# First attention layer: loading of the split Q/K operand rows with fewer DMAs, a channel order interleaved by head to match, and start-up fills moved to GpSimd

A Trainium2 kernel in raw Bass, reviewed for correctness before it was run.

## The reference

~~~python
import numpy as np
import jax
import jax.numpy as jnp
def _softmax(x, axis=-1):
    return jax.nn.softmax(x, axis=axis)
def _gelu(x):
    return jax.nn.gelu(x, approximate=True)
def _silu(x):
    return jax.nn.silu(x)
def _sigmoid(x):
    return jax.nn.sigmoid(x)
def _layernorm(x, axis=-1, eps=1e-05):
    m = jnp.mean(x, axis=axis, keepdims=True)
    v = jnp.var(x, axis=axis, keepdims=True)
    return (x - m) / jnp.sqrt(v + eps)
def _scatter_add(tgt, idx, src, axis=0):
    return tgt.at[idx].add(src)
def _segment_sum(src, seg, n):
    return jax.ops.segment_sum(src, seg, n)
kernel_name = 'mk_seq_preln_d2_jaxref_r8_a40d96'
def setup_inputs(seed: int=0):
    np.random.seed(seed)
    _w = jnp.asarray
    def _L0_attn_setup():
        import jax, jax.numpy as jnp
        import numpy as np
        D = 128
        H = 16
        HD = D // H
        EPS = 1e-06
        def _rmsnorm(x, w):
            xf = x.astype(jnp.float32)
            var = jnp.mean(xf * xf, axis=-1, keepdims=True)
            return (w * (xf * jax.lax.rsqrt(var + EPS))).astype(x.dtype)
        key = jax.random.key(seed)
        ks = jax.random.split(key, 10)
        B, N = (2, 256)
        s = 0.02
        return {'x': jax.random.normal(ks[0], (B, N, D), jnp.float32), 'Wq': jax.random.normal(ks[1], (D, D + H), jnp.float32) * s, 'bq': jnp.zeros((D + H,), jnp.float32), 'Wk': jax.random.normal(ks[2], (D, D), jnp.float32) * s, 'bk': jnp.zeros((D,), jnp.float32), 'Wv': jax.random.normal(ks[3], (D, D), jnp.float32) * s, 'bv': jnp.zeros((D,), jnp.float32), 'Wo': jax.random.normal(ks[4], (D, D), jnp.float32) * s, 'bo': jnp.zeros((D,), jnp.float32), 'qn_w': jnp.ones((HD,), jnp.float32), 'kn_w': jnp.ones((HD,), jnp.float32)}
    _L0_attn_in = _L0_attn_setup()
    def _L0_ffn_setup():
        import jax, jax.numpy as jnp
        import numpy as np
        from jax import lax
        T, B, I, M, O = (32, 64, 128, 128, 128)
        def _xavier(key, shape):
            fan_out, fan_in = shape
            limit = float(np.sqrt(6.0 / (fan_in + fan_out)))
            return jax.random.uniform(key, shape, jnp.float32, -limit, limit)
        key = jax.random.key(seed)
        ks = jax.random.split(key, 9)
        x = jax.random.normal(ks[0], (T, B, I), jnp.float32)
        return {'x': x, 'wf': _xavier(ks[1], (M, I)), 'uf': _xavier(ks[2], (M, M)), 'bf': jnp.zeros((M,), jnp.float32), 'wi': _xavier(ks[3], (M, I)), 'ui': _xavier(ks[4], (M, M)), 'bi': jnp.zeros((M,), jnp.float32), 'wc': _xavier(ks[5], (M, I)), 'uc': _xavier(ks[6], (M, M)), 'bc': jnp.zeros((M,), jnp.float32), 'wo': _xavier(ks[7], (O, I)), 'uo': _xavier(ks[8], (O, M)), 'bo': jnp.zeros((O,), jnp.float32), 'in_c': jnp.zeros((M,), jnp.float32)}
    _L0_ffn_in = _L0_ffn_setup()
    def _L1_attn_setup():
        import jax, jax.numpy as jnp
        import numpy as np
        B, N, D = (4, 256, 128)
        H = 8
        DK = D // H
        DV = D // H
        DF = 2 * DK
        CHUNK = 64
        RMS_EPS = 1e-05
        def _hedgehog(x, w, b):
            y = jnp.einsum('bhnd,ed->bhne', x, w) + b
            return jnp.concatenate([jnp.exp(y), jnp.exp(-y)], axis=-1)
        def _fused_chunk_linear_attn(q, k, v):
            b, h, n, df = q.shape
            dv = v.shape[-1]
            nc = n // CHUNK
            def to_chunks(t):
                d = t.shape[-1]
                return t.reshape(b, h, nc, CHUNK, d).transpose(2, 0, 1, 3, 4)
            qc, kc, vc = (to_chunks(q), to_chunks(k), to_chunks(v))
            mask = jnp.tril(jnp.ones((CHUNK, CHUNK), dtype=bool))
            def step(S, inp):
                qi, ki, vi = inp
                attn = jnp.einsum('bhcd,bhed->bhce', qi, ki)
                attn = jnp.where(mask, attn, 0.0)
                intra = jnp.einsum('bhce,bhev->bhcv', attn, vi)
                inter = jnp.einsum('bhcd,bhdv->bhcv', qi, S)
                S = S + jnp.einsum('bhcd,bhcv->bhdv', ki, vi)
                return (S, intra + inter)
            S0 = jnp.zeros((b, h, df, dv), dtype=q.dtype)
            _, oc = jax.lax.scan(step, S0, (qc, kc, vc))
            return oc.transpose(1, 2, 0, 3, 4).reshape(b, h, n, dv)
        key = jax.random.key(seed)
        ks = jax.random.split(key, 10)
        s = D ** (-0.5)
        x = jax.random.normal(ks[0], (B, N, D), dtype=jnp.float32)
        Wq = jax.random.normal(ks[1], (D, D), dtype=jnp.float32) * s
        Wk = jax.random.normal(ks[2], (D, D), dtype=jnp.float32) * s
        Wv = jax.random.normal(ks[3], (D, D), dtype=jnp.float32) * s
        Wo = jax.random.normal(ks[4], (D, D), dtype=jnp.float32) * s
        eye = jnp.eye(DK, dtype=jnp.float32)
        fmq_w = eye + 0.02 * jax.random.normal(ks[5], (DK, DK), dtype=jnp.float32)
        fmq_b = 0.02 * jax.random.normal(ks[6], (DK,), dtype=jnp.float32)
        fmk_w = eye + 0.02 * jax.random.normal(ks[7], (DK, DK), dtype=jnp.float32)
        fmk_b = 0.02 * jax.random.normal(ks[8], (DK,), dtype=jnp.float32)
        rms_w = 1.0 + 0.1 * jax.random.normal(ks[9], (DV,), dtype=jnp.float32)
        return {'x': x, 'Wq': Wq, 'Wk': Wk, 'Wv': Wv, 'Wo': Wo, 'fmq_w': fmq_w, 'fmq_b': fmq_b, 'fmk_w': fmk_w, 'fmk_b': fmk_b, 'rms_w': rms_w}
    _L1_attn_in = _L1_attn_setup()
    def _L1_ffn_setup():
        import jax, jax.numpy as jnp
        import numpy as np
        TOP_K = 2
        key = jax.random.key(seed)
        ks = jax.random.split(key, 6)
        B, L, D, E, F = (2, 256, 128, 8, 512)
        x = jax.random.normal(ks[0], (B, L, D), dtype=jnp.float32)
        Wg = jax.random.normal(ks[1], (D, E), dtype=jnp.float32) * D ** (-0.5)
        W1 = jax.random.normal(ks[2], (E, D, F), dtype=jnp.float32) * D ** (-0.5)
        b1 = jnp.zeros((E, F), dtype=jnp.float32)
        W2 = jax.random.normal(ks[3], (E, F, D), dtype=jnp.float32) * F ** (-0.5)
        b2 = jnp.zeros((E, D), dtype=jnp.float32)
        return {'x': x, 'Wg': Wg, 'W1': W1, 'b1': b1, 'W2': W2, 'b2': b2}
    _L1_ffn_in = _L1_ffn_setup()
    _d = {'L0_attn_x': _L0_attn_in['x'], 'L0_attn_Wq': _L0_attn_in['Wq'], 'L0_attn_bq': _L0_attn_in['bq'], 'L0_attn_Wk': _L0_attn_in['Wk'], 'L0_attn_bk': _L0_attn_in['bk'], 'L0_attn_Wv': _L0_attn_in['Wv'], 'L0_attn_bv': _L0_attn_in['bv'], 'L0_attn_Wo': _L0_attn_in['Wo'], 'L0_attn_bo': _L0_attn_in['bo'], 'L0_attn_qn_w': _L0_attn_in['qn_w'], 'L0_attn_kn_w': _L0_attn_in['kn_w'], 'L0_ffn_wf': _L0_ffn_in['wf'], 'L0_ffn_uf': _L0_ffn_in['uf'], 'L0_ffn_bf': _L0_ffn_in['bf'], 'L0_ffn_wi': _L0_ffn_in['wi'], 'L0_ffn_ui': _L0_ffn_in['ui'], 'L0_ffn_bi': _L0_ffn_in['bi'], 'L0_ffn_wc': _L0_ffn_in['wc'], 'L0_ffn_uc': _L0_ffn_in['uc'], 'L0_ffn_bc': _L0_ffn_in['bc'], 'L0_ffn_wo': _L0_ffn_in['wo'], 'L0_ffn_uo': _L0_ffn_in['uo'], 'L0_ffn_bo': _L0_ffn_in['bo'], 'L0_ffn_in_c': _L0_ffn_in['in_c'], 'L1_attn_Wq': _L1_attn_in['Wq'], 'L1_attn_Wk': _L1_attn_in['Wk'], 'L1_attn_Wv': _L1_attn_in['Wv'], 'L1_attn_Wo': _L1_attn_in['Wo'], 'L1_attn_fmq_w': _L1_attn_in['fmq_w'], 'L1_attn_fmq_b': _L1_attn_in['fmq_b'], 'L1_attn_fmk_w': _L1_attn_in['fmk_w'], 'L1_attn_fmk_b': _L1_attn_in['fmk_b'], 'L1_attn_rms_w': _L1_attn_in['rms_w'], 'L1_ffn_Wg': _L1_ffn_in['Wg'], 'L1_ffn_W1': _L1_ffn_in['W1'], 'L1_ffn_b1': _L1_ffn_in['b1'], 'L1_ffn_W2': _L1_ffn_in['W2'], 'L1_ffn_b2': _L1_ffn_in['b2']}
    _x0 = _d['L0_attn_x']
    _d['L0_attn_x'] = jax.random.normal(jax.random.fold_in(jax.random.key(seed), 1), (4, 1024, 128), dtype=_x0.dtype)
    del _x0
    return _d
def reference(L0_attn_x, L0_attn_Wq, L0_attn_bq, L0_attn_Wk, L0_attn_bk, L0_attn_Wv, L0_attn_bv, L0_attn_Wo, L0_attn_bo, L0_attn_qn_w, L0_attn_kn_w, L0_ffn_wf, L0_ffn_uf, L0_ffn_bf, L0_ffn_wi, L0_ffn_ui, L0_ffn_bi, L0_ffn_wc, L0_ffn_uc, L0_ffn_bc, L0_ffn_wo, L0_ffn_uo, L0_ffn_bo, L0_ffn_in_c, L1_attn_Wq, L1_attn_Wk, L1_attn_Wv, L1_attn_Wo, L1_attn_fmq_w, L1_attn_fmq_b, L1_attn_fmk_w, L1_attn_fmk_b, L1_attn_rms_w, L1_ffn_Wg, L1_ffn_W1, L1_ffn_b1, L1_ffn_W2, L1_ffn_b2):
    def _L0_attn_ref(x, Wq, bq, Wk, bk, Wv, bv, Wo, bo, qn_w, kn_w):
        import jax, jax.numpy as jnp
        import numpy as np
        D = 128
        H = 16
        HD = D // H
        EPS = 1e-06
        def _rmsnorm(x, w):
            xf = x.astype(jnp.float32)
            var = jnp.mean(xf * xf, axis=-1, keepdims=True)
            return (w * (xf * jax.lax.rsqrt(var + EPS))).astype(x.dtype)
        B, N, _ = x.shape
        qg = x @ Wq + bq
        Q, gate = (qg[..., :D], qg[..., D:])
        K = x @ Wk + bk
        V = x @ Wv + bv
        Q = Q.reshape(B, N, H, HD).transpose(0, 2, 1, 3)
        K = K.reshape(B, N, H, HD).transpose(0, 2, 1, 3)
        V = V.reshape(B, N, H, HD).transpose(0, 2, 1, 3)
        Q = _rmsnorm(Q, qn_w)
        K = _rmsnorm(K, kn_w)
        scores = jnp.einsum('bhqd,bhkd->bhqk', Q, K) / jnp.sqrt(jnp.float32(HD))
        attn = jax.nn.softmax(scores.astype(jnp.float32), axis=-1).astype(Q.dtype)
        out = jnp.einsum('bhqk,bhkd->bhqd', attn, V)
        out = out.transpose(0, 2, 1, 3)
        out = out * jax.nn.sigmoid(gate)[..., None]
        out = out.reshape(B, N, D)
        return out @ Wo + bo
    def _L0_ffn_ref(x, wf, uf, bf, wi, ui, bi, wc, uc, bc, wo, uo, bo, in_c):
        import jax, jax.numpy as jnp
        import numpy as np
        from jax import lax
        T, B, I, M, O = (32, 64, 128, 128, 128)
        def _xavier(key, shape):
            fan_out, fan_in = shape
            limit = float(np.sqrt(6.0 / (fan_in + fan_out)))
            return jax.random.uniform(key, shape, jnp.float32, -limit, limit)
        batch = x.shape[1]
        c0 = jnp.broadcast_to(in_c, (batch, in_c.shape[0]))
        def step(c, xt):
            ft = jax.nn.sigmoid(xt @ wf.T + c @ uf.T + bf)
            it = jax.nn.sigmoid(xt @ wi.T + c @ ui.T + bi)
            gt = jnp.tanh(xt @ wc.T + c @ uc.T + bc)
            c = ft * c + it * gt
            return (c, None)
        c_final, _ = lax.scan(step, c0, x)
        h = jnp.tanh(jnp.einsum('tbi,oi->tbo', x, wo) + c_final @ uo.T + bo)
        return h
    def _L1_attn_ref(x, Wq, Wk, Wv, Wo, fmq_w, fmq_b, fmk_w, fmk_b, rms_w):
        import jax, jax.numpy as jnp
        import numpy as np
        B, N, D = (4, 256, 128)
        H = 8
        DK = D // H
        DV = D // H
        DF = 2 * DK
        CHUNK = 64
        RMS_EPS = 1e-05
        def _hedgehog(x, w, b):
            y = jnp.einsum('bhnd,ed->bhne', x, w) + b
            return jnp.concatenate([jnp.exp(y), jnp.exp(-y)], axis=-1)
        def _fused_chunk_linear_attn(q, k, v):
            b, h, n, df = q.shape
            dv = v.shape[-1]
            nc = n // CHUNK
            def to_chunks(t):
                d = t.shape[-1]
                return t.reshape(b, h, nc, CHUNK, d).transpose(2, 0, 1, 3, 4)
            qc, kc, vc = (to_chunks(q), to_chunks(k), to_chunks(v))
            mask = jnp.tril(jnp.ones((CHUNK, CHUNK), dtype=bool))
            def step(S, inp):
                qi, ki, vi = inp
                attn = jnp.einsum('bhcd,bhed->bhce', qi, ki)
                attn = jnp.where(mask, attn, 0.0)
                intra = jnp.einsum('bhce,bhev->bhcv', attn, vi)
                inter = jnp.einsum('bhcd,bhdv->bhcv', qi, S)
                S = S + jnp.einsum('bhcd,bhcv->bhdv', ki, vi)
                return (S, intra + inter)
            S0 = jnp.zeros((b, h, df, dv), dtype=q.dtype)
            _, oc = jax.lax.scan(step, S0, (qc, kc, vc))
            return oc.transpose(1, 2, 0, 3, 4).reshape(b, h, n, dv)
        b, n, d = x.shape
        split = lambda t: t.reshape(b, n, H, -1).transpose(0, 2, 1, 3)
        q = split(x @ Wq.T)
        k = split(x @ Wk.T)
        v = split(x @ Wv.T)
        q = _hedgehog(q, fmq_w, fmq_b)
        k = _hedgehog(k, fmk_w, fmk_b)
        scale = q.shape[-1] ** (-0.5)
        o = _fused_chunk_linear_attn(q * scale, k, v)
        o = o * jax.lax.rsqrt(jnp.mean(o * o, axis=-1, keepdims=True) + RMS_EPS) * rms_w
        o = o.transpose(0, 2, 1, 3).reshape(b, n, H * DV)
        return o @ Wo.T
    def _L1_ffn_ref(x, Wg, W1, b1, W2, b2):
        import jax, jax.numpy as jnp
        import numpy as np
        TOP_K = 2
        b, l, d = x.shape
        E = Wg.shape[1]
        xt = x.reshape(b * l, d)
        N = xt.shape[0]
        S = jax.nn.sigmoid(xt @ Wg)
        G, I = jax.lax.top_k(S, TOP_K)
        h = jax.nn.gelu(jnp.einsum('nd,edf->enf', xt, W1) + b1[:, None, :])
        y = jnp.einsum('enf,efd->end', h, W2) + b2[:, None, :]
        combine = jnp.zeros((N, E), dtype=x.dtype).at[jnp.arange(N)[:, None], I].add(G)
        out = jnp.einsum('ne,end->nd', combine, y)
        return out.reshape(b, l, d)
    x = L0_attn_x
    x = x + _L0_attn_ref(_layernorm(x, axis=-1), L0_attn_Wq, L0_attn_bq, L0_attn_Wk, L0_attn_bk, L0_attn_Wv, L0_attn_bv, L0_attn_Wo, L0_attn_bo, L0_attn_qn_w, L0_attn_kn_w)
    x = x + _L0_ffn_ref(_layernorm(x, axis=-1), L0_ffn_wf, L0_ffn_uf, L0_ffn_bf, L0_ffn_wi, L0_ffn_ui, L0_ffn_bi, L0_ffn_wc, L0_ffn_uc, L0_ffn_bc, L0_ffn_wo, L0_ffn_uo, L0_ffn_bo, L0_ffn_in_c)
    x = x + _L1_attn_ref(_layernorm(x, axis=-1), L1_attn_Wq, L1_attn_Wk, L1_attn_Wv, L1_attn_Wo, L1_attn_fmq_w, L1_attn_fmq_b, L1_attn_fmk_w, L1_attn_fmk_b, L1_attn_rms_w)
    x = x + _L1_ffn_ref(_layernorm(x, axis=-1), L1_ffn_Wg, L1_ffn_W1, L1_ffn_b1, L1_ffn_W2, L1_ffn_b2)
    return x
_drawn_inputs = setup_inputs
def setup_inputs(seed=0):
    import zlib
    import numpy as np
    out = dict(_drawn_inputs(seed))
    spreads = {'L0_attn_bq': (0.0, 0.271),
     'L0_attn_bk': (0.0, 2.0),
     'L0_attn_bv': (0.0, 0.1),
     'L0_attn_bo': (0.0, 0.1),
     'L0_attn_qn_w': (1.0, 0.6),
     'L0_attn_kn_w': (1.0, 0.6),
     'L0_ffn_bf': (0.0, 0.1),
     'L0_ffn_bi': (0.0, 0.1),
     'L0_ffn_bc': (0.0, 0.1),
     'L0_ffn_bo': (0.0, 0.1),
     'L0_ffn_in_c': (0.0, 0.1),
     'L1_ffn_b1': (0.0, 0.1),
     'L1_ffn_b2': (0.0, 0.1)}
    factors = {'L0_attn_Wq': 11.565,
     'L0_attn_Wk': 7.733,
     'L1_attn_fmq_b': 3.564,
     'L1_attn_fmk_b': 3.245,
     'L0_attn_Wv': 2.693}
    for name, (base, spread) in spreads.items():
        noise = np.random.default_rng([zlib.crc32(name.encode()), seed]).standard_normal(out[name].shape)
        drawn = base * np.exp(spread * noise) if base else spread * noise
        out[name] = jnp.asarray(drawn.astype(out[name].dtype))
    for name, factor in factors.items():
        out[name] = (out[name] * factor).astype(out[name].dtype)
    return out
~~~

## The kernel before

This version passed the check below.

Parts that the change does not touch are left out, as marked.

~~~python
import math
from contextlib import ExitStack
import concourse.bass as bass
from concourse import mybir
F32 = mybir.dt.float32
BF16 = mybir.dt.bfloat16
I32 = mybir.dt.int32
ALU = mybir.AluOpType
ACT = mybir.ActivationFunctionType
AX_X = mybir.AxisListType.X
AX_XY = mybir.AxisListType.XY
P = 128
D = 128
B, N = 4, 1024
TB = N // P
NT = B * TB
HT = TB // 2
HN = N // 2
LN_EPS = 1e-5
H0, HD = 16, 8
HG = 4
NG = H0 // HG
VW = 32
SPLITS = 3
COMBOS = SPLITS * SPLITS
KROWS = 96
W0 = 3 * D + H0
RMS0_EPS = 1e-6
SLOTS = 2 * 2 * TB
SHIFT_ROW = COMBOS * HD
SHIFT_ABOVE = 40.0
PROBS = 8
LOADS = 16 * 2 * COMBOS
H1, DK = 8, 16
DF = 2 * DK
G1 = 2
RMS1_EPS = 1e-5
E, F = 8, 512
FT = F // P
GATES_AT, TANH_AT = 10, (18, 23, 26)
NCONST = 5 * P + E * E + 1
RSQRT_MAGIC = float(0x5F3759DF)
class Steps:
    def __init__(self, eng, sem, base, per):
        self.eng, self.sem, self.base, self.per, self.n = eng, sem, base, per, 0
    def go(self, ins):
        self.n += 1
        ins.then_inc(self.sem, 1)
    def wait(self):
        self.eng.wait_ge(self.sem, self.base + self.n)
    def did(self, ins):
        self.go(ins)
        self.wait()
    def end(self):
        assert self.n == self.per, self.n
LATE = (("h", 4), ("hT", 9), ("x2T", 2), ("qf0", 0), ("qf1", 0), ("kf0", 1), ("kf1", 1), ("v", 1), ("kt0", 0), ("kt1", 4),
# ... lines 57 to 59 left out
LATE_PHASES = (("start", 0, 1, (("", 0, True, False),)),
# ... lines 61 to 63 left out
def late_order(has_linear, has_experts):
    experts = []
    if has_experts:
        def up(e):
            return [f"up{e}{f}" for f in range(FT)]
        experts = ["cT", "b2"] + up(0)
        for e in range(E):
            experts += (up(e + 1) if e + 1 < E else []) + [f"down{e}{t}" for t in range(HT)]
    order = []
    for job, fill in LATE if has_linear else ():
        order += [job] + experts[:fill]
        experts = experts[fill:]
    return order + experts
class Banks:
    def __init__(self, n):
# ... lines 79 to 87 left out
    def at(self, name, job, i):
        first, per, place = self.phases[name]
        bank, n = place[job]
        return bank, (i - first) * per[bank] + n
RSQRT_STEPS = 11
LN_STEPS = 4 + 3 + 3 + 1 + RSQRT_STEPS
def rsqrt(v, s, out, x, t, half):
    s.did(v.tensor_scalar(half.bitcast(I32), x.bitcast(I32), 1, None, ALU.logical_shift_right))
    s.did(v.tensor_scalar(out.bitcast(I32), half.bitcast(I32), -1.0, RSQRT_MAGIC, ALU.mult, ALU.add))
    for _ in range(3):
        s.did(v.tensor_tensor(t, out, out, ALU.mult))
        s.did(v.scalar_tensor_tensor(t, t, -0.5, x, ALU.mult, ALU.mult))
        s.did(v.scalar_tensor_tensor(out, t, 1.5, out, ALU.add, ALU.mult))
def layernorm(v, s, out, x, st, w, ready):
    v.memset(w[:, 6], 0.0)
    for u in range(HT):
        s.go(v.bn_stats(st[:, u], x[:, u]))
    s.wait()
    s.go(v.tensor_tensor(w[:, 0], st[:, :, 1], st[:, :, 4], ALU.add))
    s.go(v.tensor_tensor(w[:, 1], st[:, :, 1], st[:, :, 4], ALU.subtract))
    s.go(v.tensor_tensor(w[:, 2], st[:, :, 2], st[:, :, 5], ALU.add))
    s.wait()
    s.go(v.tensor_scalar(w[:, 6], w[:, 0], 0.5, None, ALU.mult))
    s.go(v.scalar_tensor_tensor(w[:, 3], w[:, 1], 0.25, w[:, 1], ALU.mult, ALU.mult))
    s.go(v.tensor_scalar(w[:, 4], w[:, 2], 1.0 / D, LN_EPS, ALU.mult, ALU.add))
    s.wait()
    s.did(v.tensor_tensor(w[:, 0], w[:, 3], w[:, 4], ALU.add))
    rsqrt(v, s, w[:, 5], w[:, 0], w[:, 1], w[:, 2])
    for u in range(HT):
        ins = v.tensor_scalar(out[:, u], x[:, u], w[:, 6, u:u + 1], w[:, 5, u:u + 1], ALU.subtract, ALU.mult)
    ins.then_inc(ready, 1)
def build(nc, x, w_qkvg, b_qkvg, qn_w, kn_w, w_o0, b_o0, w_gates, u_gates, b_gates, w_h, u_h, b_h, c_in,
          w_q1, w_k1, w_v1, w_o1, fm_q, fm_k, fb_q, fb_k, rms_w, w_g, w_1, b_1, w_2, b_2, consts, out):
    with ExitStack() as ctx:
        def sb(name, shape, dt=F32):
            return ctx.enter_context(nc.sbuf_tensor(name, shape, dt))
        def sem(name):
            return ctx.enter_context(nc.semaphore(name))
        qk_dram = nc.dram_tensor("qk_splits", (B, SPLITS, 2, P, N), BF16, kind="Internal").ap()
        shift_dram = nc.dram_tensor("shift_splits", (SPLITS, HG * TB, P), BF16, kind="Internal").ap()
        X = sb("X", [P, NT, D])
# ... lines 129 to 139 left out
        ps = ctx.enter_context(nc.psum_tensor("ps", [P, 8, 512], F32))
        S = ps[:, 0:4, :].rearrange("p (s j) q -> p s j q", s=2)
        O = ps[:, 4:6, :]
        SIDE = 6
# ... lines 144 to 150 left out
        PHASES = [("lead", -1, 0, 1, 0, 0), ("grow", 0, 1, 1, 1, 0), ("steady", 1, B - 1, 1, 1, 1),
# ... lines 152 to 168 left out
        s_const = sem("s_const"); s_x = sem("s_x"); s_prep = sem("s_prep"); s_prep_pe = sem("s_prep_pe")
        s_zero = sem("s_zero"); s_pool = sem("s_pool")
        front_steps = sem("front_steps"); post_steps = sem("post_steps"); att_steps = sem("att_steps")
        xn_ready = sem("xn_ready"); qkn_ready = sem("qkn_ready"); x1n_ready = sem("x1n_ready")
        split_ready = sem("split_ready"); split_stored = sem("split_stored"); gate_exp = sem("gate_exp")
        loaded = [sem("loaded0"), sem("loaded1")]
        v_staged = [sem("v_staged0"), sem("v_staged1")]
        scores_ready = sem("scores_ready"); probs_ready = sem("probs_ready"); probs_used = sem("probs_used")
# ... lines 177 to 184 left out
        FRONT_STEPS = LN_STEPS + 3 + RSQRT_STEPS + 1 + 3 + 2
        POST_STEPS = 1 + LN_STEPS + 1 + 2
        L1_STEPS = 2 * LN_STEPS + 2 + RSQRT_STEPS + 1 + 2 + 2 * HT + 4
        MOE_STEPS = 3 * E
        CONST_LOADS = 11
        LATE_LOADS = 13
# ... lines 191 to 193 left out
        with ExitStack() as part:
            def pb(name, shape, dt=F32):
                return part.enter_context(nc.sbuf_tensor(name, shape, dt))
# ... lines 197 to 207 left out
            wF = pb("wF", [P, 7, HT])
            rr = pb("rr", [P, 4, 2 * H0 * HT])
            xn = pb("xn", [P, HT, D])
            xnT = pb("xnT", [D, HN])
            qk = pb("qk", [P, HT, 2 * D])
            sq = pb("sq", [P, HT, 2 * D])
            rest = pb("rest", [P, 2, HN])
            split = pb("split", [P, SPLITS, 2, HN], BF16)
            VG = pb("VG", [P, NT, D + H0])
            G = pb("G", [P, NT, H0])
            gexp = pb("gexp", [P, HT, H0])
            Q_st = pb("Q_st", [KROWS, 2, HG, N], BF16)
            K_st = pb("K_st", [KROWS, 2, HG, N], BF16)
            V_st = pb("V_st", [P, 2, TB, HG, VW])
            prob = pb("prob", [P, PROBS, 2, HN])
            OT = pb("OT", [P, 2, HN])
# ... lines 224 to 232 left out
            shift = pb("shift", [HG * TB, P])
            shift_split = pb("shift_split", [HG * TB, SPLITS, P], BF16)
            block = part.enter_context(nc.Block())
            def phases(eng, body):
# ... lines 237 to 247 left out
            @block.sync
            def _(sp):
                sp.dma_start(X[:, 0:TB], x[0:N].rearrange("(t p) d -> p t d", p=P)).then_inc(s_x, 16)
                loads = ((wqkvg, w_qkvg), (bqkvg, b_qkvg.partition_broadcast(P)), (qnw, qn_w.partition_broadcast(P)),
                         (kscale, kn_w.partition_broadcast(P)), (const_sb, consts), (wo0, w_o0), (bo0, b_o0.partition_broadcast(P)),
                         (wg3, w_gates), (ug3, u_gates), (bg3, b_gates), (c0, c_in))
                assert len(loads) == CONST_LOADS
                for dst, src in loads:
                    sp.dma_start(dst[:], src).then_inc(s_const, 16)
                sp.dma_start(X[:, TB:], x[N:].rearrange("(t p) d -> p t d", p=P)).then_inc(s_x, 16)
                def store_splits(b, hp):
                    sp.wait_ge(split_ready, 2 * b + hp + 1)
                    sp.dma_start(qk_dram[b, :, :, :, hp * HN:(hp + 1) * HN].rearrange("s a p t -> p (s a) t"),
                                 split[:].rearrange("p s a t -> p (s a) t")).then_inc(split_stored, 16)
                def load_group(b, hp, i, before_it=True):
                    if i == 0 and hp == 0:
                        sp.wait_ge(split_stored, 32 * (b + 1))
                    if before_it:
                        sp.wait_ge(scores_ready, 2 * SLOTS * (2 * b + hp - 1) + SLOTS * (i + 1))
                    heads = (2 * hp + i) * HG * HD
                    for c in range(SPLITS):
                        for s in range(SPLITS):
                            row = HD * (SPLITS * c + s)
                            for a, dst, which in ((0, Q_st, c), (1, K_st, s)):
                                sp.dma_start(dst[row:row + HD, i],
                                             qk_dram[b, which, a, heads:heads + HG * HD, :].rearrange("(j d) t -> d j t", d=HD)
                                             ).then_inc(loaded[i], 16)
                sp.wait_ge(s_zero, 3)
                sp.dma_start(K_st[SHIFT_ROW:SHIFT_ROW + SPLITS], Q_st[0:SPLITS]).then_inc(ones_loaded, 16)
                sp.wait_ge(ones_loaded, 16)
                store_splits(0, 0)
                store_splits(0, 1)
                load_group(0, 0, 0, False)
                load_group(0, 0, 1, False)
                sp.wait_ge(s_prep, 5)
                shifted = sp.value_load(shift_flag[0:1, 0:1], min_val=0, max_val=1)
                def load_shift(it, i):
                    with sp.If(shifted != 0):
                        sp.wait_ge(shift_ready, 2 * it + i + 1)
                        sp.dma_start(shift_dram.rearrange("s r q -> r s q"), shift_split[:]).then_inc(shift_stored, 16)
                        sp.wait_ge(shift_stored, 16 * (2 * it + i + 1))
                        sp.dma_start(Q_st[SHIFT_ROW:SHIFT_ROW + SPLITS, i].rearrange("p j t -> p (j t)"),
                                     shift_dram.rearrange("s r q -> s (r q)")).then_inc(shift_loaded, 16)
                with sp.Fori(0, B - 1) as b:
                    for hp in range(2):
                        load_shift(2 * b + hp, 0)
                        store_splits(b + 1, hp)
                        load_shift(2 * b + hp, 1)
                        load_group(b + hp, 1 - hp, 0)
                        load_group(b + hp, 1 - hp, 1)
                load_shift(2 * B - 2, 0)
                load_shift(2 * B - 2, 1)
                load_group(B - 1, 1, 0)
                load_group(B - 1, 1, 1)
                load_shift(2 * B - 1, 0)
                load_shift(2 * B - 1, 1)
            @block.gpsimd
            def _(pool):
                pool.memset(V_st[:], 0.0).then_inc(s_pool, 1)
                pool.wait_ge(s_pool, 1)
                pool.memset(V_st[:, :, :, :, HD:HD + 1], 1.0).then_inc(s_pool, 1)
                pool.wait_ge(s_pool, 2)
                def stage(b, hp, i, phase):
                    if i == 0 and hp == 0:
                        k, n = banks.at(phase, "m3", 2 * b - 1)
                        pool.wait_ge(free[k], n)
                    if phase != "lead":
                        pool.wait_ge(probs_used, SLOTS * (2 * b + hp - 1) + SLOTS // 2 * (i + 1))
                    heads = (2 * hp + i) * HG * HD
                    pool.tensor_copy(V_st[:, i, :, :, 0:HD],
                                     VG[:, bass.ds(b * TB, TB), heads:heads + HG * HD].rearrange("p k (j d) -> p k j d", d=HD)
                                     ).then_inc(v_staged[i], 1)
                stage(0, 0, 0, "lead")
                stage(0, 0, 1, "lead")
                for hp in range(2):
                    for i in range(2):
                        stage(hp, 1 - hp, i, "grow")
                with pool.Fori(1, B - 1) as b:
                    for hp in range(2):
                        for i in range(2):
                            stage(b + hp, 1 - hp, i, "steady")
                for i in range(2):
                    stage(B - 1, 1, i, "shrink")
            @block.vector
            def _(v):
                v.memset(Q_st[64:KROWS], 0.0).then_inc(s_zero, 1)
                v.memset(K_st[64:KROWS], 0.0).then_inc(s_zero, 1)
                v.memset(row_max[:], 0.0).then_inc(max_taken, 1)
                v.memset(Q_st[0:SPLITS], 1.0).then_inc(s_zero, 1)
                v.wait_ge(s_const, 16 * CONST_LOADS)
                v.scalar_tensor_tensor(kscale[:], qnw[:], float(HD) ** -0.5, kscale[:], ALU.mult, ALU.mult).then_inc(s_prep, 1)
                v.tensor_scalar(ug3[:], ug3[:], 0.5, None, ALU.mult).then_inc(s_prep, 1)
                v.tensor_scalar(bg3[:, 0:2], bg3[:, 0:2], 0.5, None, ALU.mult).then_inc(s_prep, 1)
                v.tensor_scalar(C2[:], c0[:].to_broadcast([D, N]), 2.0, None, ALU.mult).then_inc(c_ready, 1)
                v.wait_ge(s_prep, 3)
                v.tensor_reduce(bound[:], kscale[:], AX_X, ALU.max, apply_absolute_value=True).then_inc(s_prep, 1)
                v.wait_ge(s_prep, 4)
                v.tensor_scalar(shift_flag[:], bound[0:1], float(HD), SHIFT_ABOVE, ALU.mult, ALU.is_gt).then_inc(s_prep, 1)
                v.wait_ge(s_prep, 5)
                shifted = v.value_load(shift_flag[0:1, 0:1], min_val=0, max_val=1)
                v.wait_ge(s_x, 32)
                def body(name, b, hp, has_front, has_att, has_post):
                    it = 2 * b + hp
                    f = Steps(v, front_steps, (it + 2) * FRONT_STEPS, FRONT_STEPS)
                    q = Steps(v, post_steps, (it - 2) * POST_STEPS, POST_STEPS)
                    TF = (b + 1) * TB + hp * HT
                    TP = (b - 1) * TB + hp * HT
                    XP = X[:, bass.ds(TP, HT)] if has_post else None
                    def product(job):
                        k, n = banks.at(name, job, it)
                        v.wait_ge(full[k], n)
                        return k
                    def was_read(job):
                        k, n = banks.at(name, job, it)
                        v.wait_ge(free[k], n)
                    def output(unit):
# ... lines 364 to 370 left out
                        a = Steps(v, att_steps, (4 * it + unit) * 2, 2)
                        a.did(v.reciprocal(r[:, 0], oT[:, :, :, HD]))
                        a.did(v.tensor_tensor(r[:, 1], r[:, 0], G[:, T4, bass.ds(g * HG, HG)], ALU.mult))
                        a.end()
                        v.tensor_tensor(att[:, T4, bass.ds(g * HG * HD, HG * HD)].rearrange("p t (j d) -> p t j d", d=HD),
                                        oT[:, :, :, 0:HD], r[:, 1].unsqueeze(3).to_broadcast([P, HT, HG, HD]), ALU.mult).then_inc(free[k], 1)
                    def largest_scores(i):
                        with v.If(shifted != 0):
# ... lines 379 to 385 left out
                            e = Steps(v, shift_steps, (2 * it + i) * 5, 5)
                            e.did(v.tensor_scalar(shift[:], ps[0:HG * TB, 0, 0:P], -1.0, None, ALU.mult))
                            for s in range(2):
                                e.did(v.tensor_copy(shift_split[:, s], shift[:]))
                                e.did(v.tensor_tensor(shift[:], shift[:], shift_split[:, s], ALU.subtract))
                            e.end()
                            v.tensor_copy(shift_split[:, 2], shift[:]).then_inc(shift_ready, 1)
# ... lines 393 to 398 left out
                    if has_post:
                        k = product("attT")
                        v.tensor_copy(attT[:], ps[:, k]).then_inc(free[k], 1)
                    if has_front:
                        k = product("xT")
                        v.tensor_copy(xnT[:], ps[:, k]).then_inc(free[k], 1)
                    if has_post:
                        k = product("wo")
                        v.tensor_tensor(XP, ps[:, k].rearrange("p (t d) -> p t d", t=HT), XP, ALU.add).then_inc(free[k], 1)
                        was_read("wo")
                        q.did(v.tensor_tensor(XP, XP, bo0[:].unsqueeze(1).to_broadcast([P, HT, D]), ALU.add))
                    if has_front:
                        for u in range(HT):
                            k = product(f"m{u}")
                            v.tensor_tensor(qk[:, u], ps[:, k, 0:2 * D], bqkvg[:, 0:2 * D], ALU.add)
                            v.tensor_tensor(VG[:, TF + u], ps[:, k, 2 * D:W0], bqkvg[:, 2 * D:W0], ALU.add).then_inc(free[k], 1)
                    if has_post:
                        layernorm(v, q, x1n[:], XP, st, work, x1n_ready)
                    if has_front:
                        was_read("m3")
                        f.did(v.tensor_tensor(sq[:], qk[:], qk[:], ALU.mult))
                        f.did(v.tensor_reduce(rr[:, 1], sq[:].rearrange("p t (h d) -> p (t h) d", d=HD), AX_X, ALU.add))
                        f.did(v.tensor_scalar(rr[:, 0], rr[:, 1], 1.0 / HD, RMS0_EPS, ALU.mult, ALU.add))
                        rsqrt(v, f, rr[:, 3], rr[:, 0], rr[:, 1], rr[:, 2])
                        qk_heads = qk[:].rearrange("p t (h d) -> p (t h) d", d=HD)
                        f.did(v.tensor_tensor(qk_heads, qk_heads, rr[:, 3].unsqueeze(2).to_broadcast([P, HT * 2 * H0, HD]), ALU.mult))
                        v.tensor_tensor(qk[:, :, D:], qk[:, :, D:], kscale[:].unsqueeze(1).to_broadcast([P, HT, D]), ALU.mult).then_inc(qkn_ready, 1)
                    if has_post:
                        k = product("x1T")
                        v.tensor_copy(xn1T[:, bass.ds(TP * P, HN)], ps[:, k]).then_inc(free[k], 1)
                    if has_att:
                        output(0)
                    if has_front:
                        if not (name == "lead" and hp == 0):
                            v.wait_ge(split_stored, 16 * (it + 2))
                        for a, job in ((0, "q"), (1, "k")):
                            k = product(job)
                            f.did(v.tensor_copy(split[:, 0, a], ps[:, k]))
                            v.tensor_tensor(rest[:, a], ps[:, k], split[:, 0, a], ALU.subtract).then_inc(free[k], 1)
                        was_read("q")
                        was_read("k")
                        f.did(v.tensor_copy(split[:, 1], rest[:]))
                        v.tensor_tensor(split[:, 2], rest[:], split[:, 1], ALU.subtract).then_inc(split_ready, 1)
                        v.wait_ge(gate_exp, it + 3)
                        f.did(v.tensor_scalar(gexp[:], gexp[:], 1.0, None, ALU.add))
                        f.go(v.reciprocal(G[:, bass.ds(TF, HT)], gexp[:]))
                        f.end()
# ... lines 446 to 449 left out
                    if has_post:
                        for job in "fig":
                            was_read(job)
                        CP = C2[:, bass.ds(hp * HN, HN)]
                        q.go(v.scalar_tensor_tensor(tg[:, 0], tg[:, 0], 1.0, CP, ALU.add, ALU.mult))
                        q.did(v.scalar_tensor_tensor(tg[:, 1], tg[:, 1], 1.0, tg[:, 2], ALU.add, ALU.mult))
                        v.scalar_tensor_tensor(CP, tg[:, 0], 0.5, tg[:, 1], ALU.mult, ALU.add).then_inc(c_ready, 1)
                        q.end()
                    if has_att:
# ... lines 459 to 491 left out
            def _(pe):
# ... lines 493 to 495 left out
                def body(name, b, hp, has_front, has_att, has_post):
                    it = 2 * b + hp
                    def bank(job):
                        k, n = banks.at(name, job, it)
                        if not (isinstance(n, int) and n == 1):
                            pe.wait_ge(free[k], n - 1)
                        return k
                    def transposed(job, src):
                        k = bank(job)
# ... lines 505 to 518 left out
                    def qk_transpose(a):
                        pe.wait_ge(qkn_ready, it + 3)
                        transposed("qk"[a], lambda t: qk[:, t, a * D:(a + 1) * D])
                    def att_transpose():
                        pe.wait_ge(post_steps, (it - 2) * POST_STEPS + 1)
# ... lines 524 to 560 left out
                    def all_scores(i):
                        with pe.If(shifted != 0):
                            with pe.Fori(0, HG) as j:
                                with pe.Fori(0, TB // 2) as t:
                                    for u in range(2):
# ... lines 566 to 569 left out
                                        for half in range(2):
                                            mm = pe.matmul(S[:, u, half], Q_st[0:SHIFT_ROW, i, j, bass.ds((2 * t + u) * P, P)],
                                                           K_st[0:SHIFT_ROW, i, j, half * HN:(half + 1) * HN], start=True, stop=True)
                                        mm.then_inc(max_scores, 1)
                            pe.wait_ge(max_taken, 1 + (2 * it + i + 1) * HG * TB)
                            pe.transpose(ps[0:HG * TB, 0, 0:P], row_max[:], ident).then_inc(max_turned, 1)
                            pe.wait_ge(shift_loaded, 16 * (2 * it + i + 1))
                    def scores(n):
                        i, m = n // (2 * 2 * TB), n % (2 * 2 * TB)
                        qh, kt, pair = m // (2 * TB), (m // 2) % TB, m % 2
                        if m == 0:
                            pe.wait_ge(loaded[i], LOADS * (it + 1))
                            all_scores(i)
                        if n >= 2:
                            pe.wait_ge(probs_ready, 2 * SLOTS * it + n - 1)
                        for j in range(2):
                            mm = pe.matmul(S[:, n % 2, j], K_st[:, i, 2 * pair + j, kt * P:(kt + 1) * P],
                                           Q_st[:, i, 2 * pair + j, qh * HN:(qh + 1) * HN], start=True, stop=True)
                        mm.then_inc(scores_ready, 1)
                    def values(slot):
# ... lines 590 to 617 left out
        with ExitStack() as part:
            def pb(name, shape, dt=F32):
                return part.enter_context(nc.sbuf_tensor(name, shape, dt))
# ... lines 621 to 681 left out
            @block.sync
            def _(sp):
                loads = ((wh, w_h), (uh, u_h), (bh, b_h), (wq1, w_q1), (wk1, w_k1), (wv1, w_v1), (wo1, w_o1), (fmq, fm_q), (fmk, fm_k),
                         (rmsw, rms_w), (wg, w_g))
                assert len(loads) + 2 == LATE_LOADS
                for dst, src in loads:
                    sp.dma_start(dst[:], src).then_inc(w_loaded, 16)
                sp.dma_start(fb[:, 0:1], fb_q).then_inc(w_loaded, 16)
                sp.dma_start(fb[:, 1:2], fb_k).then_inc(w_loaded, 16)
                for dst, src in ((w1, w_1), (w2, w_2), (b1, b_1), (b2, b_2)):
                    sp.dma_start(dst[:], src).then_inc(we_loaded, 16)
                def store(phase, b, tag, hf, has_linear, has_experts):
                    if has_experts:
                        m = half_of(b, tag, hf, phase) - 1
                        wait_free(sp, phase, f"down{E - 1}{tag}", b)
                        sp.dma_start(out[bass.ds(m * HN, HN), :].rearrange("(t p) d -> p t d", p=P), X[:, bass.ds(m * HT, HT)]).then_inc(stored, 16)
                halves(sp, store)
                sp.wait_ge(stored, 16 * 2 * B)
            @block.vector
            def _(v):
# ... lines 702 to 707 left out
                v.tensor_tensor(fmk[:], fmk[:], signs, ALU.mult).then_inc(s_prep2, 1)
                v.tensor_tensor(fb[:], fb[:], sign_col.to_broadcast([D, 2]), ALU.mult).then_inc(s_prep2, 1)
                v.wait_ge(s_prep2, 7)
                v.tensor_scalar(fb[:, 0:1], fb[:, 0:1], -0.5 * math.log(DF), None, ALU.add).then_inc(s_prep2, 1)
                v.wait_ge(s_prep_pe, 2)
                v.tensor_copy(wqf[:], ps[:, 0, 0:2 * D]).then_inc(s_prep2, 1)
                v.tensor_copy(wkf[:], ps[:, 1, 0:2 * D]).then_inc(s_prep2, 1)
                def body(phase, b, tag, hf, has_linear, has_experts):
# ... lines 716 to 719 left out
                    XE = X[:, bass.ds((h - 1) * HT, HT)] if has_experts else None
                    def product(job):
                        return wait_full(v, phase, job + tag, b)
                    def was_read(job):
                        wait_free(v, phase, job + tag, b)
                    if has_experts:
                        v.wait_ge(l1_steps, h * L1_STEPS)
                    for job in late_order(has_linear, has_experts):
                        if job == "hT":
                            k = product("hT")
                            v.tensor_tensor(X4, ps[:, k].rearrange("p (t d) -> p t d", t=HT), X4, ALU.add).then_inc(free[k], 1)
                            was_read("hT")
                            layernorm(v, s, xn2[:], X4, st, work, xn2_ready)
# ... lines 733 to 750 left out
                        elif job[0] == "S":
                            c = int(job[1])
                            k = product(job)
                            v.tensor_tensor(state[:, (c + 1) % 2], ps[:, k, 0:G1 * P].rearrange("p (g v) -> p g v", g=G1),
                                            blocks.unsqueeze(1).to_broadcast([P, G1, P]), ALU.mult).then_inc(free[k], 1)
                        elif job == "on1":
                            v.wait_ge(squared1, 2 * h + 2)
# ... lines 758 to 770 left out
                        elif job == "wo1":
                            k = product("wo1")
                            v.tensor_tensor(X4, ps[:, k].rearrange("p (t d) -> p t d", t=HT), X4, ALU.add).then_inc(free[k], 1)
                            was_read("wo1")
                            layernorm(v, s, xn3[:], X4, st, work, xn3_ready)
# ... lines 776 to 779 left out
                        elif job == "gate":
# ... lines 781 to 783 left out
                            for t in range(HT):
                                mine = sg[:, t].unsqueeze(2).to_broadcast([P, E, E])
                                other = sg[:, t].unsqueeze(1).to_broadcast([P, E, E])
                                s.go(v.tensor_tensor(pairs[:, 0, t * E:(t + 1) * E], other, mine, ALU.is_gt))
                                s.go(v.tensor_tensor(pairs[:, 1, t * E:(t + 1) * E], other, mine, ALU.is_equal))
                            s.wait()
                            p4 = pairs[:, 1].rearrange("p (t e) f -> p t e f", t=HT)
                            s.did(v.tensor_tensor(p4, p4, before.unsqueeze(1).to_broadcast([P, HT, E, E]), ALU.mult))
                            s.did(v.tensor_tensor(pairs[:, 0], pairs[:, 0], pairs[:, 1], ALU.add))
                            s.did(v.tensor_reduce(rr1[:, 0], pairs[:, 0], AX_X, ALU.add))
                            s.go(v.scalar_tensor_tensor(comb[:, hf].rearrange("p t e -> p (t e)"), rr1[:, 0], 2.0,
                                                        sg[:].rearrange("p t e -> p (t e)"), ALU.is_lt, ALU.mult))
# ... lines 796 to 799 left out
                        elif job == "b2":
                            k = product("b2")
                            v.tensor_tensor(XE, ps[:, k].rearrange("p (t d) -> p t d", t=HT), XE, ALU.add).then_inc(free[k], 1)
                        elif job[:4] == "down" and int(job[-1]) == HT - 1:
                            e = int(job[4])
# ... lines 805 to 808 left out
                            for t in range(HT):
                                row = X[:, (h - 1) * HT + t]
                                ins = v.scalar_tensor_tensor(row, ps[:, k, t * D:(t + 1) * D], comb[:, 1 - hf, t, e:e + 1], row, ALU.mult, ALU.add)
                                if t < HT - 1:
                                    m.go(ins)
# ... lines 814 to 819 left out
            def _(act):
                act.wait_ge(s_prep2, 10)
                act.wait_ge(we_loaded, 64)
                def body(phase, b, tag, hf, has_linear, has_experts):
                    for job in late_order(has_linear, has_experts):
# ... lines 825 to 827 left out
                        elif job[1:2] == "f":
                            a, dst, g = (0, Qf, int(job[2])) if job[0] == "q" else (1, Kf, int(job[2]))
                            k = wait_full(act, phase, job + tag, b)
                            act.activation(dst[:, g], ps[:, k], ACT.Exp, bias=fb[:, a:a + 1]).then_inc(free[k], 1)
                        elif job[:2] == "kt":
                            k = wait_full(act, phase, job + tag, b)
# ... lines 834 to 855 left out
            def _(pe):
# ... lines 857 to 861 left out
                def body(phase, b, tag, hf, has_linear, has_experts):
                    h = half_of(b, tag, hf, phase)
                    def bank(job):
                        return wait_free(pe, phase, job + tag, b, 1)
                    def was_read(job):
                        wait_free(pe, phase, job + tag, b)
# ... lines 868 to 877 left out
                    def outer(c):
# ... lines 879 to 885 left out
                        for g in range(G1):
                            cols = slice(((c % 2) * G1 + g) * P, ((c % 2) * G1 + g + 1) * P)
                            if not first:
                                pe.matmul(ps[:, k, cols], state[:, c % 2, g], Qf[:, g, c * P:(c + 1) * P], start=True, stop=False, skip_group_check=True)
# ... lines 890 to 967 left out
                            e, f = int(job[2]), int(job[3])
                            k = bank(job)
                            pe.matmul(ps[:, k], w1[:, e, f * P:(f + 1) * P], xn1T[:, bass.ds((h - 1) * HN, HN)], start=True, stop=True).then_inc(full[k], 1)
                        elif job[:4] == "down":
                            e, t = int(job[4]), int(job[5])
                            k = banks.at(phase, f"down{e}{tag}", b)[0]
                            if t == 0:
                                bank(f"down{e}")
                                was_read(f"up{e}{FT - 1}")
                            for f in range(FT):
                                mm = pe.matmul(ps[:, k, t * D:(t + 1) * D], hid[:, e % 2, f, t * P:(t + 1) * P], w2[:, e, f], start=(f == 0), stop=(f == FT - 1))
                            if t == HT - 1:
                                mm.then_inc(full[k], 1)
                halves(pe, body)
def _layout(np, a):
    def diagonal(w):
        o = np.zeros((H1, DK, H1, 2, DK), w.dtype)
        for h in range(H1):
            for sign in range(2):
                o[h, :, h, sign, :] = w.T
        return o.reshape(D, 2 * D)
    wq, bq = a["L0_attn_Wq"], a["L0_attn_bq"]
    consts = np.zeros((P, NCONST), np.float32)
    consts[:, 0:P] = np.eye(P)
    consts[:, P:2 * P] = np.triu(np.ones((P, P)))
    consts[:, 2 * P:3 * P] = np.kron(np.eye(HG), np.ones((VW, VW)))
    consts[:, 3 * P:5 * P] = np.tile(np.repeat([1.0, -1.0], DK), 2 * HG)
    consts[:, 5 * P:5 * P + E * E] = np.tril(np.ones((E, E)), -1).reshape(E * E)
    consts[:, 5 * P + E * E] = np.tile(np.repeat([1.0, -1.0], DK), HG)
    return dict(
        x=a["L0_attn_x"].reshape(NT * P, D),
        w_qkvg=np.concatenate([wq[:, :D], a["L0_attn_Wk"], a["L0_attn_Wv"], wq[:, D:]], 1),
        b_qkvg=np.concatenate([bq[:D], a["L0_attn_bk"], a["L0_attn_bv"], bq[D:]]),
        qn_w=np.tile(a["L0_attn_qn_w"], H0), kn_w=np.tile(a["L0_attn_kn_w"], H0),
        w_o0=a["L0_attn_Wo"], b_o0=a["L0_attn_bo"],
        w_gates=np.stack([a["L0_ffn_w" + c].T for c in "fic"], 1),
        u_gates=np.stack([a["L0_ffn_u" + c].T for c in "fic"], 1),
        b_gates=np.stack([a["L0_ffn_b" + c] for c in "fic"], 1),
        w_h=a["L0_ffn_wo"].T, u_h=a["L0_ffn_uo"].T, b_h=a["L0_ffn_bo"].reshape(D, 1), c_in=a["L0_ffn_in_c"].reshape(D, 1),
        w_q1=a["L1_attn_Wq"], w_k1=a["L1_attn_Wk"], w_v1=a["L1_attn_Wv"].T, w_o1=a["L1_attn_Wo"].T,
        fm_q=diagonal(a["L1_attn_fmq_w"]), fm_k=diagonal(a["L1_attn_fmk_w"]),
        fb_q=np.tile(a["L1_attn_fmq_b"], H1).reshape(D, 1), fb_k=np.tile(a["L1_attn_fmk_b"], H1).reshape(D, 1),
        rms_w=np.tile(a["L1_attn_rms_w"], H1).reshape(D, 1),
        w_g=a["L1_ffn_Wg"], w_1=a["L1_ffn_W1"].transpose(1, 0, 2), b_1=a["L1_ffn_b1"].reshape(E, FT, P).transpose(2, 0, 1),
        w_2=a["L1_ffn_W2"].reshape(E, FT, P, D).transpose(2, 0, 1, 3), b_2=a["L1_ffn_b2"],
        consts=consts,
    )
def kernel(**inputs):
    import numpy as _np
    import concourse.bacc as _bacc
    from concourse import mybir as _mybir
    from concourse.bass_utils import run_bass_kernel_spmd as _run
    nc = _bacc.Bacc("TRN2", target_bir_lowering=False, num_devices=1)
    laid = _layout(_np, {k: _np.asarray(v) for k, v in inputs.items()})
    arrays, args = {}, {}
    for name, a in laid.items():
        a = _np.ascontiguousarray(a)
        arrays[f"in_{name}"] = a
        args[name] = nc.dram_tensor(f"in_{name}", a.shape, _mybir.dt.from_np(a.dtype), kind="ExternalInput").ap()
    out = nc.dram_tensor("out_rows", (NT * P, D), _mybir.dt.float32, kind="ExternalOutput").ap()
    build(nc, out=out, **args)
    r = _run(nc, [arrays], core_ids=[0])
    return r.results[0]["out_rows"].reshape(B, N, D)
~~~

## The change

The change cuts the DMAs that build each group's stacked bf16 Q and K operands from eighteen to six. The Q and K channels are stored dimension-major within each group of four heads, by permuting weights, biases and norm weights on the host, so that one operand row is a contiguous run of 4096 elements in DRAM. One DMA per split then fills 24 partitions of `Q_st` through a broadcast source, and another fills 24 partitions of `K_st` from all three K splits. The per-head RMS reduction and scaling follow the new order, and the constant fills of `Q_st` and `K_st` move from VectorE to GpSimd.

~~~diff
--- before.py
+++ after.py
@@ -29,9 +29,9 @@
 SLOTS = 2 * 2 * TB
 SHIFT_ROW = COMBOS * HD
 SHIFT_ABOVE = 40.0
 PROBS = 8
-LOADS = 16 * 2 * COMBOS
+LOADS = 16 * 2 * SPLITS
 H1, DK = 8, 16
 DF = 2 * DK
 G1 = 2
 RMS1_EPS = 1e-5
@@ -265,14 +265,13 @@
                     if before_it:
                         sp.wait_ge(scores_ready, 2 * SLOTS * (2 * b + hp - 1) + SLOTS * (i + 1))
                     heads = (2 * hp + i) * HG * HD
                     for c in range(SPLITS):
-                        for s in range(SPLITS):
-                            row = HD * (SPLITS * c + s)
-                            for a, dst, which in ((0, Q_st, c), (1, K_st, s)):
-                                sp.dma_start(dst[row:row + HD, i],
-                                             qk_dram[b, which, a, heads:heads + HG * HD, :].rearrange("(j d) t -> d j t", d=HD)
-                                             ).then_inc(loaded[i], 16)
+                        rows = slice(HD * SPLITS * c, HD * SPLITS * (c + 1))
+                        q_rows = qk_dram[b, c, 0, heads:heads + HG * HD, :].rearrange("(d j) t -> d (j t)", d=HD)
+                        k_rows = qk_dram[b, :, 1, heads:heads + HG * HD, :].rearrange("s (d j) t -> s d (j t)", d=HD)
+                        sp.dma_start(Q_st[rows, i].rearrange("p j t -> p (j t)"), q_rows.unsqueeze(0).to_broadcast([SPLITS, HD, HG * N])).then_inc(loaded[i], 16)
+                        sp.dma_start(K_st[rows, i].rearrange("p j t -> p (j t)"), k_rows).then_inc(loaded[i], 16)
                 sp.wait_ge(s_zero, 3)
                 sp.dma_start(K_st[SHIFT_ROW:SHIFT_ROW + SPLITS], Q_st[0:SPLITS]).then_inc(ones_loaded, 16)
                 sp.wait_ge(ones_loaded, 16)
                 store_splits(0, 0)
@@ -302,8 +301,11 @@
                 load_shift(2 * B - 1, 0)
                 load_shift(2 * B - 1, 1)
             @block.gpsimd
             def _(pool):
+                pool.memset(Q_st[0:SPLITS], 1.0).then_inc(s_zero, 1)
+                pool.memset(K_st[64:KROWS], 0.0).then_inc(s_zero, 1)
+                pool.memset(Q_st[64:KROWS], 0.0).then_inc(s_zero, 1)
                 pool.memset(V_st[:], 0.0).then_inc(s_pool, 1)
                 pool.wait_ge(s_pool, 1)
                 pool.memset(V_st[:, :, :, :, HD:HD + 1], 1.0).then_inc(s_pool, 1)
                 pool.wait_ge(s_pool, 2)
@@ -329,12 +331,9 @@
                 for i in range(2):
                     stage(B - 1, 1, i, "shrink")
             @block.vector
             def _(v):
-                v.memset(Q_st[64:KROWS], 0.0).then_inc(s_zero, 1)
-                v.memset(K_st[64:KROWS], 0.0).then_inc(s_zero, 1)
                 v.memset(row_max[:], 0.0).then_inc(max_taken, 1)
-                v.memset(Q_st[0:SPLITS], 1.0).then_inc(s_zero, 1)
                 v.wait_ge(s_const, 16 * CONST_LOADS)
                 v.scalar_tensor_tensor(kscale[:], qnw[:], float(HD) ** -0.5, kscale[:], ALU.mult, ALU.mult).then_inc(s_prep, 1)
                 v.tensor_scalar(ug3[:], ug3[:], 0.5, None, ALU.mult).then_inc(s_prep, 1)
                 v.tensor_scalar(bg3[:, 0:2], bg3[:, 0:2], 0.5, None, ALU.mult).then_inc(s_prep, 1)
@@ -416,13 +415,13 @@
                         layernorm(v, q, x1n[:], XP, st, work, x1n_ready)
                     if has_front:
                         was_read("m3")
                         f.did(v.tensor_tensor(sq[:], qk[:], qk[:], ALU.mult))
-                        f.did(v.tensor_reduce(rr[:, 1], sq[:].rearrange("p t (h d) -> p (t h) d", d=HD), AX_X, ALU.add))
+                        f.did(v.tensor_reduce(rr[:, 1].rearrange("p (u j) -> p u j", j=HG), sq[:].rearrange("p t (g d j) -> p (t g) j d", d=HD, j=HG), AX_X, ALU.add))
                         f.did(v.tensor_scalar(rr[:, 0], rr[:, 1], 1.0 / HD, RMS0_EPS, ALU.mult, ALU.add))
                         rsqrt(v, f, rr[:, 3], rr[:, 0], rr[:, 1], rr[:, 2])
-                        qk_heads = qk[:].rearrange("p t (h d) -> p (t h) d", d=HD)
-                        f.did(v.tensor_tensor(qk_heads, qk_heads, rr[:, 3].unsqueeze(2).to_broadcast([P, HT * 2 * H0, HD]), ALU.mult))
+                        qk_heads = qk[:].rearrange("p t (g d j) -> p (t g) d j", d=HD, j=HG)
+                        f.did(v.tensor_tensor(qk_heads, qk_heads, rr[:, 3].rearrange("p (u j) -> p u j", j=HG).unsqueeze(2).to_broadcast([P, HT * 2 * NG, HD, HG]), ALU.mult))
                         v.tensor_tensor(qk[:, :, D:], qk[:, :, D:], kscale[:].unsqueeze(1).to_broadcast([P, HT, D]), ALU.mult).then_inc(qkn_ready, 1)
                     if has_post:
                         k = product("x1T")
                         v.tensor_copy(xn1T[:, bass.ds(TP * P, HN)], ps[:, k]).then_inc(free[k], 1)
@@ -985,8 +984,10 @@
         for h in range(H1):
             for sign in range(2):
                 o[h, :, h, sign, :] = w.T
         return o.reshape(D, 2 * D)
+    def interleaved(w):
+        return w.reshape(-1, NG, HG, HD).swapaxes(2, 3).reshape(w.shape)
     wq, bq = a["L0_attn_Wq"], a["L0_attn_bq"]
     consts = np.zeros((P, NCONST), np.float32)
     consts[:, 0:P] = np.eye(P)
     consts[:, P:2 * P] = np.triu(np.ones((P, P)))
@@ -995,11 +996,11 @@
     consts[:, 5 * P:5 * P + E * E] = np.tril(np.ones((E, E)), -1).reshape(E * E)
     consts[:, 5 * P + E * E] = np.tile(np.repeat([1.0, -1.0], DK), HG)
     return dict(
         x=a["L0_attn_x"].reshape(NT * P, D),
-        w_qkvg=np.concatenate([wq[:, :D], a["L0_attn_Wk"], a["L0_attn_Wv"], wq[:, D:]], 1),
-        b_qkvg=np.concatenate([bq[:D], a["L0_attn_bk"], a["L0_attn_bv"], bq[D:]]),
-        qn_w=np.tile(a["L0_attn_qn_w"], H0), kn_w=np.tile(a["L0_attn_kn_w"], H0),
+        w_qkvg=np.concatenate([interleaved(wq[:, :D]), interleaved(a["L0_attn_Wk"]), a["L0_attn_Wv"], wq[:, D:]], 1),
+        b_qkvg=np.concatenate([interleaved(bq[:D]), interleaved(a["L0_attn_bk"]), a["L0_attn_bv"], bq[D:]]),
+        qn_w=np.tile(np.repeat(a["L0_attn_qn_w"], HG), NG), kn_w=np.tile(np.repeat(a["L0_attn_kn_w"], HG), NG),
         w_o0=a["L0_attn_Wo"], b_o0=a["L0_attn_bo"],
         w_gates=np.stack([a["L0_ffn_w" + c].T for c in "fic"], 1),
         u_gates=np.stack([a["L0_ffn_u" + c].T for c in "fic"], 1),
         b_gates=np.stack([a["L0_ffn_b" + c] for c in "fic"], 1),
~~~

## The check

The check is the build for the chip, then a run in the instruction-level simulator with its race detector on. The run must end, and the outputs must be finite and agree with the reference within bounds. The ways it can end:

A. it passes
B. a data race: two accesses to the same memory (SBUF, PSUM or DRAM) that nothing orders, a PSUM bank conflict among them
C. a semaphore race: a wait that different increments can meet, or an increment or clear that is not ordered with a wait and can change what the wait sees
D. deadlock or hang: instructions wait on each other for ever, whether the build finds the cycle, the simulator stops, or the run times out
E. NaN or inf turns up in an output or on the way
F. wrong values: finite, but they differ from the reference by more than the check allows
G. a read of memory that was never written or still holds another tile's data, or an access out of bounds
H. the build refuses the kernel: no space, an operand or instruction that the hardware rules do not allow, or a check of the builder such as low-precision accumulation
I. the chip stops the program with an error

## The review, before the run

**Operand rows.** The old loop put Q split `c` and K split `s` in row `8*(3c+s)+d`. The new `rows` is `24c..24c+23`. The Q source is `[3, 8, 4096]` with the leading dim broadcast, so partition `24c+8s+d` receives split `c`, dimension `d`. The K source has leading dim `s`, so the same partition receives split `s`, dimension `d`. All nine combinations survive and rows 0..71 are covered once. `SHIFT_ROW` stays 72, because `COMBOS` is unchanged.

**Channel order.** `interleaved` turns `(g, j, d)` into `(g, d, j)`, so a channel is `32g+4d+j`. The load reads `"(d j) t -> d (j t)"`. With `j` step 1024 and `t` step 1 over 1024, the two merge into one run of 4096. `Q_st[:, i, j, ...]` therefore still selects head `j`. Both `w_qkvg` and `b_qkvg` are permuted, for Q and K alike. `np.tile(np.repeat(w, HG), NG)` gives `w[d]` at `32g+4d+j`. V, the gates and `wo0` keep their order, which is right because only the Q·K contraction sees the permutation.

**RMS step.** `sq` viewed as `"p t (g d j) -> p (t g) j d"` is `[128, 32, 4, 8]`, with free steps 32, 1 and 4. Here g counts 8 over the 256 Q and K columns, and 8*32 = 256 lets `t` and `g` merge. The reduction over the last axis gives `[128, 32, 4]`, which matches `rr[:, 1]` with its 128 values. The scaling has three free dims, `[32, 8, 4]`, with a zero step in the middle. `output` already uses three free dims, and zero steps before the last dim appear in `sg[:, t].unsqueeze(1)`. The `f.did` count is unchanged, so `FRONT_STEPS` holds.

**`loaded[i]`.** Each `load_group` issues 3*2 DMAs of 16, which is 96, and `LOADS = 16 * 2 * SPLITS` is 96. PE waits for `LOADS * (it + 1)`. The next load into slot `i` waits for `scores_ready` of the previous trip's group `i`, so later increments cannot meet an earlier wait and no operand row is overwritten while being read.

**`qk_dram`.** The first load of a batch still follows `sp.wait_ge(split_stored, 32 * (b + 1))`. Both halves of all splits have landed before the wider K read, and later stores go to another batch.

**Fills.** GpSimd now increments `s_zero` three times and SP waits for 3. Only then does SP copy `Q_st[0:SPLITS]` into the K shift rows. It waits for `ones_loaded` before the loads overwrite rows 0..2 of `Q_st`. PE reads rows 75..95 after `loaded`, whose DMAs were issued after the `s_zero` wait, so the order carries through. Rows 72..95 are written in both tensors. The new fills overlap neither each other nor `V_st`, so they need no waits among themselves.

**Numerics.** The eight squares of a head are added over the same `d` values, and the splits and products are the same. No new overflow path appears.

**Least trusted place.** The two load DMAs have differently split sides: the destination is `[24, 4096]` and the source `[3, 8, 4096]`. Both hold 98304 elements in the same flat order. Every other visible DMA appears to give both sides the same shape, so a builder that demands equal shapes would refuse this one. The Trainium skill's "DMA: Bandwidth & Descriptors" says a later SBUF dim that steps whole partitions mis-addresses. The code avoids writing that by keeping 24 partitions in dim 0 and blocking on the DRAM side. The same page allows a source to repeat. What remains open is whether the builder checks the shape or the element count, and whether it rebalances the SBUF side into 3 by 8.

**Chances:** A 70%, B 4%, C 2%, D 2%, E 1%, F 6%, G 2%, H 12%, I 1%.

Forecast: A

## The result

The version failed with a data race.

~~~text
RaceCondition: Serialization hazard (Pool instruction with Q7 core 0 writing SBUF partitions 64-79 then Pool instruction with Q7 core 4 writing SBUF partitions 64-79): the earlier instruction is Pool instruction #7 and engine Pool is only synchronized with Pool instructions through #4 when the current instruction issues; two Q7 cores both reading, or both writing, the same 16 SBUF partitions at the same time can corrupt data and hang the Pool engine (seen on trn2 hardware). Make the Pool engine wait for the earlier instruction's completion before it issues the current one.
Earlier instruction:
I-346 :  PL Memset out=[dt.bfloat16@Q_st_set+524288:[[8192, 32], [1, 8192]]] mode=Const constant=0  update:S[s_zero]++1
Current instruction:
I-347 :  PL Memset out=[dt.float32@V_st_set:[[2048, 128], [1, 2048]]] mode=Const constant=0  update:S[s_pool]++1
~~~

## The repair

A later version passed the same check. Against the failing version:

~~~diff
--- before.py
+++ after.py
@@ -299,18 +299,19 @@
                 load_group(B - 1, 1, 0)
                 load_group(B - 1, 1, 1)
                 load_shift(2 * B - 1, 0)
                 load_shift(2 * B - 1, 1)
             @block.gpsimd
             def _(pool):
                 pool.memset(Q_st[0:SPLITS], 1.0).then_inc(s_zero, 1)
                 pool.memset(K_st[64:KROWS], 0.0).then_inc(s_zero, 1)
                 pool.memset(Q_st[64:KROWS], 0.0).then_inc(s_zero, 1)
+                pool.wait_ge(s_zero, 3)
                 pool.memset(V_st[:], 0.0).then_inc(s_pool, 1)
                 pool.wait_ge(s_pool, 1)
                 pool.memset(V_st[:, :, :, :, HD:HD + 1], 1.0).then_inc(s_pool, 1)
                 pool.wait_ge(s_pool, 2)
                 def stage(b, hp, i, phase):
                     if i == 0 and hp == 0:
                         k, n = banks.at(phase, "m3", 2 * b - 1)
                         pool.wait_ge(free[k], n)
                     if phase != "lead":
~~~

## Why

The fault lies in the fills that moved to GpSimd. After the change the Pool queue begins with these lines:

`pool.memset(Q_st[0:SPLITS], 1.0).then_inc(s_zero, 1)`
`pool.memset(K_st[64:KROWS], 0.0).then_inc(s_zero, 1)`
`pool.memset(Q_st[64:KROWS], 0.0).then_inc(s_zero, 1)`
`pool.memset(V_st[:], 0.0).then_inc(s_pool, 1)`

No wait stands between them. They fill different bytes, so no byte is written twice. The checker's rule here concerns which Q7 core writes which group of 16 partitions.

The message names the third and fourth of these fills. `I-346` writes `Q_st_set+524288:[[8192, 32], [1, 8192]]`. A row of `Q_st` holds 2*4*1024 = 8192 elements, and 64*8192 = 524288, so this is partitions 64 to 95. `I-347` writes all 128 partitions of `V_st`, 2*8*4*32 = 2048 elements in each.

The tool puts Q7 core 0 on partitions 64-79 in the first and core 4 on the same partitions in the second. That fits cores counted from the instruction's start partition: a 32-partition fill at 64 gives its first 16 to core 0, while a fill from 0 reaches 64-79 at its fifth block, core 4. One message shows this numbering; it does not state the general rule.

The Pool queue's program order does not make core 4 wait until core 0 has finished the earlier fill. The tool says Pool is synchronized only through instruction #4, and the earlier fill is #7. Two cores may therefore write the same 16 partitions at once.

On the same counting, the earlier neighbours give no conflict. `K_st[64:KROWS]` and `Q_st[64:KROWS]` have the same start and height, so the same core serves each block in both. `Q_st[0:SPLITS]` uses core 0 on partitions 0 to 2, as the `V_st` fill does. The `K_st` fill should conflict with `V_st` just as the reported one does; the message shows one pair.

Before the change, VectorE did the three fills. The Pool queue then began with `pool.memset(V_st[:], 0.0)`, and every visible Pool instruction covered all 128 partitions from partition 0.

The repair is one line, `pool.wait_ge(s_zero, 3)`, before the `V_st` fill. All visible increments of `s_zero` are those three fills, so 3 means that all have completed, both at partition 64 included. The Pool engine then does not issue the full-height fill early. This is a real order by completion semaphore, which is what the message asks for, so it cures the hazard. SP's own `sp.wait_ge(s_zero, 3)` is unaffected.

Nothing else differs between the failing and the passing version. The DMA loads, `LOADS`, the interleaved channels and the RMS views stayed as they were and passed.

The evidence does not settle whether a wait placed elsewhere, or the fills in another order, would also pass.

## On a chip

It can fail there: the tool message says that two cores writing the same 16 partitions at once can corrupt data and hang the Pool engine, and that this was seen on trn2 hardware. The Trainium skill's "GPSIMD Engine Reference" supports the premise that consecutive Pool instructions do not order the eight cores, though the harm it describes is a stale read. No chip run of this kernel is shown.

## The review in hindsight

The step that went wrong is "The new fills overlap neither each other nor `V_st`, so they need no waits among themselves." It took disjoint bytes as enough and never asked which core serves which partitions. The hazard was given 4%.

The code held a warning. Fills starting at partitions 0, 64 and 64, with heights 3, 32 and 32, are followed without a wait by one of 128 partitions. The skill page on GpSimd says that Pool instructions are not a barrier between cores, which should have put every unwaited pair under suspicion.

That page alone would not have decided it. It says core k serves partitions 16k to 16k+15 of every instruction, which taken literally puts core 4 on 64-79 in both fills. The tool's core 0 for the fill starting at 64 is what shows otherwise.

The review gave its least trust to the shapes of the load DMAs. The repaired version keeps those DMAs and passes, so that doubt is closed as far as this check goes. Its counts for `loaded[i]` and its account of the channel order also stand.

## What to carry to other kernels

When work moves from another engine to GpSimd, list the Pool instructions that no completion wait separates, adjacent or not, with their start partition and height, and check whether two different cores could serve the same 16 partitions. Disjoint bytes do not make such a pair safe for the checker, and the Pool queue's program order does not order the cores.
